# A change to a kernel

A Trainium2 kernel in raw Bass. Each change is traced through the code before it is run; then its result is given, and at the end why.

## The inputs

From the reference program:

~~~python
kernel_name = 'mk_macaron_d1_jaxref_r4_0d79b4'
~~~

The reference program's inputs, by name, type and shape:

~~~text
L0_attn_x: float32 [8, 512, 256]
L0_attn_Wk: float32 [64, 256]
L0_attn_bk: float32 [64]
L0_attn_Wv: float32 [256, 256]
L0_attn_bv: float32 [256]
L0_attn_Wq: float32 [64, 256]
L0_attn_bq: float32 [64]
L0_attn_gamma: float32 [256]
L0_attn_beta: float32 [256]
L0_ffn_wqkv: float32 [2, 256, 1536]
L0_ffn_q_scale: float32 [2, 64]
L0_ffn_k_scale: float32 [2, 64]
L0_ffn_wo: float32 [2, 512, 256]
L0_ffn_ln_g: float32 [2, 256]
L0_ffn_ln_b: float32 [2, 256]
L0_ffn_w1: float32 [2, 256, 1364]
L0_ffn_b1: float32 [2, 1364]
L0_ffn_w2: float32 [2, 682, 256]
L0_ffn_b2: float32 [2, 256]
~~~

## The kernel

This version passes the check below. Parts that the changes do not touch are left out, as marked.

~~~python
import numpy as np
import concourse.bass as bass
from concourse import mybir
from contextlib import ExitStack
F32 = mybir.dt.float32
F32R = mybir.dt.float32r
BF16 = mybir.dt.bfloat16
ALU = mybir.AluOpType
ACT = mybir.ActivationFunctionType
AX = mybir.AxisListType
P = 128
B, N, D = 8, 512, 256
DEPTH, HEADS, DH = 2, 8, 64
INNER = HEADS * DH
WINDOW = 128
HID = int(D * 4 * 2 / 3)
DS = 64
NT = N // P
KT = D // P
PAIRS = HEADS // 2
MT = -(-HID // P)
# ... lines 22 to 25 left out
LN_EPS = 1e-5
LAYERS = 2 * DEPTH
NLEV = 7
def build(nc, A, passes=2, do_ttt=True):
    ctx = ExitStack()
    with ctx:
        def sb(name, shape, dt=F32):
            return ctx.enter_context(nc.sbuf_tensor(name, shape, dt))
        credits = {}
        def sem(name, credit=1):
            made = ctx.enter_context(nc.semaphore(name))
            credits[id(made)] = (made, credit)
            return made
        def at(which, count):
            value = count + credits[id(which)][1]
            return max(value, 1) if isinstance(value, int) else value
        HL = 2
        Y = sb("Y", [P, B * NT, D])
# ... lines 44 to 50 left out
        b1 = sb("b1", [P, DEPTH, 2, MT])
        b2 = sb("b2", [P, DEPTH, D])
        ident = sb("ident", [P, P])
        maskb = sb("maskb", [P, 2, 2, WINDOW], BF16)
        small = sb("small", [P, 4])
        h = sb("h", [P, NT, D])
        hT = sb("hT", [P, HL, KT * (N + 1)], F32R)
# ... lines 58 to 72 left out
        rden = sb("rden", [P, HEADS])
        pT = sb("pT", [P, HEADS, 2, P])
        oT = sb("oT", [P, HL, PAIRS, P], F32R)
# ... lines 76 to 84 stand in the diff
        uT = sb("uT", [P, 2, MT, 2 * P])
        xb = sb("xb", [P, 2, D])
        rot_s = nc.dram_tensor("rot_scaled", (DEPTH, P, NT * 4 * DH), F32).ap()
# ... lines 88 to 90 left out
        bank = [ctx.enter_context(nc.psum_tensor(f"bank{i}", [P, 512], F32)) for i in range(8)]
        s_w = sem("weights_loaded", 0)
        s_const = sem("constants_ready", 0)
        s_settled = sem("settled", 0)
# ... lines 95 to 101 stand in the diff
        sqq, sqk = sem("sqq"), sem("sqk")
        rotq, rotk = sem("rotq"), sem("rotk")
        ssk_done, ssq_done = sem("ssk_done"), sem("ssq_done")
# ... lines 105 to 111 left out
        qt_hi, qt_lo, kt_hi, kt_lo, v_sb = sem("qt_hi"), sem("qt_lo"), sem("kt_hi"), sem("kt_lo"), sem("v_sb")
# ... lines 113 to 118 left out
        pt_sb = sem("pt_sb")
# ... lines 120 to 123 left out
        st_moved = [sem("st_moved0", 0), sem("st_moved1", 0)]
        st_done, mv_done, rs_done = sem("st_done"), sem("mv_done"), sem("rs_done")
        h2n_done = sem("h2n_done", 4)
        h2t_ps = sem("h2t_ps", 2)
        h2t_hi, h2t_lo = sem("h2t_hi"), sem("h2t_lo")
# ... lines 129 to 133 left out
        xf_done = sem("xf_done", 4)
        def settle(e):
            e.sem_inc(s_settled, 1)
        DP = D // 2
        def columns(buf, part, lo, n):
            return buf[:, part, :].rearrange("p (k c) -> p k c", k=KT)[:, :, lo:lo + n]
# ... lines 140 to 143 left out
        def idx(L, b, t):
            return 4 * b + (32 * L + t)
        def xt(buf, b, t):
            if isinstance(b, int):
                return buf[:, 4 * b + t, :]
            return buf[:, bass.ds(4 * b + t, 1), :].rearrange("p a d -> p (a d)")
        def xts(buf, b, t, k, lo, hi, p0=0, p1=P):
            if isinstance(b, int):
                return buf[p0:p1, 4 * b + t:4 * b + t + k, lo:hi]
            return buf[p0:p1, bass.ds(4 * b + t, k), lo:hi]
        s_pln = sem("variance_guarded")
# ... lines 155 to 162 left out
        def cut(ap, n):
            return ap.rearrange("p (a c) -> p a c", a=n)
# ... lines 165 to 179 left out
        def dve_entry(e):
            with e.Fori(0, B // 2) as bb:
                for i in range(2):
# ... lines 183 to 194 left out
                    for t in range(NT):
                        m = e.tensor_scalar(xt(Y, 2 * bb + i, t), x[:, t, :], mv0[:, i, t, 0:1], rs0[:, i, t:t + 1], ALU.subtract, ALU.mult)
                        m.then_inc(s_ln, 1)
                    e.wait_ge(s_ln, at(s_ln, 8 * bb + 4 * i + 4))
                    m = e.nop()
                    m.then_inc(xw_used[i], 1)
        def pool_entry(e):
            with e.Fori(0, B // 2) as bb:
                for i in range(2):
# ... lines 204 to 206 left out
                    e.tensor_scalar(va0[:, i, :], mv0[:, i, :, 1], LN_EPS, None, ALU.add).then_inc(s_va0, 1)
                    e.wait_ge(s_va0, at(s_va0, g + 1))
                    e.tensor_tensor(rs0[:, i, :], va0[:, i, :], small[:, 0:1].to_broadcast([P, NT]), ALU.pow).then_inc(s_rs0, 1)
        def sp_exit(e, ps):
            src = x_in if ps == 0 else x_out
            e.wait_ge(xf_done, at(xf_done, idx(DEPTH * ps + DEPTH - 1, B - 1, NT - 1) + 1))
            settle(e)
            with e.Fori(0, B // 2) as bb:
                for i in range(2):
                    e.wait_ge(xw_stored[i], at(xw_stored[i], 16 * bb + (64 * ps - 0)))
                    settle(e)
                    e.dma_start(xw[i], seq(src, 2 * bb + i)).then_inc(xw_loaded[i], 16)
# ... lines 219 to 225 left out
        def dve_exit(e, ps):
            with e.Fori(0, B // 2) as bb:
                for i in range(2):
# ... lines 229 to 231 left out
                    e.scalar_tensor_tensor(x, y, 0.5, x, ALU.mult, ALU.add).then_inc(xw_mixed[i], 1)
# ... lines 233 to 262 left out
        t_x, t_st, t_mv, t_va, t_rs = (two_sems("ttt_" + k) for k in ("x", "stats", "mv", "var", "rstd"))
# ... lines 264 to 272 left out
        def sp_mid(e):
            e.wait_ge(xf_done, at(xf_done, idx(DEPTH - 1, B - 1, NT - 1) + 1))
# ... lines 275 to 277 left out
            def store_y(bb, i):
                e.wait_ge(t_y[i], at(t_y[i], NT * bb + NT))
                settle(e)
                e.dma_start(seq(x_out, 2 * bb + i), Y[:, bass.ds(8 * bb + 4 * i, NT), :]).then_inc(xw_stored[i], 16)
# ... lines 282 to 298 left out
        T_DONE = sem("ttt_done")
# ... lines 300 to 313 left out
        def load_chunk(e, c):
# ... lines 315 to 317 left out
            if name == "wo":
                src = A["wo"][d].rearrange("(k p) n -> p k n", p=P)
                dst = staged(c, PAIRS * D).rearrange("p (k n) -> p k n", k=PAIRS)
            else:
                src = A[name][d, k * P:(k + 1) * P, :]
                dst = staged(c, 3 * INNER)
            e.dma_start(dst, src).then_inc(wp_loaded[c % 3], 16)
# ... lines 325 to 328 left out
            e.dma_start(wqkv_s[d], wqkv[:, :, :, :].rearrange("p k s n -> p (k s n)").bitcast(F32)).then_inc(wp_stored, 16)
            e.dma_start(w1_s[d], w1[:, :, :, :].rearrange("p k s n -> p (k s n)").bitcast(F32)).then_inc(wp_stored, 16)
            e.dma_start(wo_s[d], wo[:, :, :, :].rearrange("p s a n -> p (s a n)").bitcast(F32)).then_inc(wp_stored, 16)
# ... lines 332 to 356 stand in the diff
                view = wqkv_s[L % 2].rearrange("p (k s c n) -> p k s c n", k=KT, s=HL, c=3)
                for c, used in ((1, k_ps), (0, q_ps), (2, v_ps)):
                    e.wait_ge(used, at(used, 32 * L))
# ... lines 360 to 368 left out
                e.dma_start(w1[:, :, :, :].rearrange("p k s n -> p (k s n)").bitcast(F32), w1_s[dd]).then_inc(w1_loaded, 16)
                if L % DEPTH and dd == 0:
                    load_w2(L)
# ... lines 372 to 399 stand in the diff
            e.dma_start(b1[:, :, :, :].rearrange("p a b c -> p (a b c)"), A["b1"]).then_inc(w, 16)
            e.dma_start(ident[:, :], A["ident"]).then_inc(w, 16)
            e.dma_start(pick[:, :], A["pick"]).then_inc(w, 16)
            e.dma_start(t2[:, 0, :], A["mask"]).then_inc(w, 16)
            e.dma_start(h2[:, :, :].rearrange("p t d -> p (t d)"), A["rot"]).then_inc(w, 16)
# ... lines 405 to 411 left out
            for ps in range(passes):
                transformer(ps)
                if ps == 0 and do_ttt:
                    sp_mid(e)
                    e.wait_ge(T_DONE, at(T_DONE, 1))
# ... lines 417 to 421 left out
        def _(e):
            def A1(L, b, t):
                m = idx(L, b, t)
                minus_half = small[:, 0:1].to_broadcast([P, HEADS])
# ... lines 426 to 432 stand in the diff
                e.wait_ge(kr_step, at(kr_step, m + 1))
                e.wait_ge(rk_done, at(rk_done, m + 1))
                e.tensor_tensor(heads(kr), heads(kr), r[:, t, 0, :].unsqueeze(2).to_broadcast([P, HEADS, DH]), ALU.mult).then_inc(krot, 1)
                e.wait_ge(rotq, at(rotq, m + 1))
# ... lines 437 to 443 stand in the diff
                e.tensor_tensor(r[:, t, 1, :], ssg[:, 1, :], minus_half, ALU.pow).then_inc(rq_done, 1)
            def NP(L, b, t, j):
                n = idx(L, b, t)
                wide = 2 * WINDOW if t else WINDOW
                e.wait_ge(rden_done, at(rden_done, 4 * n + j + 1))
                e.tensor_tensor(pr[:, 2 * j:2 * j + 2, 0:wide], pr[:, 2 * j:2 * j + 2, 0:wide],
                                rden[:, 2 * j:2 * j + 2].unsqueeze(2).to_broadcast([P, 2, wide]), ALU.mult).then_inc(pn_done, 1)
            def XB(L, b, t):
                n, dd = idx(L, b, t), L % 2
                e.wait_ge(xa_done, at(xa_done, n + 1))
                e.wait_ge(xf_done, at(xf_done, n - 1))
# ... lines 455 to 464 stand in the diff
                    if prev:
# ... lines 466 to 472 stand in the diff
                LN(L, b, 1)
            def transformer(ps):
                A1(DEPTH * ps, 0, 0)
                for L in range(DEPTH * ps, DEPTH * ps + DEPTH):
                    first, last = L == DEPTH * ps, L == DEPTH * ps + DEPTH - 1
                    sequence(L, 0, None if first else (L - 1, B - 1), (L, 1))
                    for b in range(1, B - 1):
                        sequence(L, b, (L, b - 1), (L, b + 1))
                    sequence(L, B - 1, (L, B - 2), None if last else (L + 1, 0))
                for t in range(NT):
                    XB(L, B - 1, t)
            def rstd(i, count):
                e.wait_ge(t_mv[i], at(t_mv[i], count))
                settle(e)
                e.tensor_scalar(va0[:, i, :], mv0[:, i, :, 1], LN_EPS, None, ALU.add).then_inc(t_va[i], 1)
                e.wait_ge(t_va[i], at(t_va[i], count))
                e.tensor_tensor(rs0[:, i, :], va0[:, i, :], small[:, 0:1].to_broadcast([P, NT]), ALU.pow).then_inc(t_rs[i], 1)
# ... lines 490 to 493 left out
            def ttt(bb, more):
                for i in pair:
                    e.wait_ge(t_w[i], at(t_w[i], NT * bb))
                    e.wait_ge(t_y_ps[i], at(t_y_ps[i], NT * bb))
                    settle(e)
                    e.memset(state[i], 0.0).then_inc(T_ZERO[i], 1)
                for l in range(LV):
                    for i in pair:
# ... lines 502 to 504 left out
                        e.tensor_tensor(m_up[i][l % 2], n_up[i], tri[:, 5 + l:6 + l, :].to_broadcast([P, NT, P]), ALU.mult).then_inc(t_m[i], 1)
# ... lines 506 to 511 left out
            e.memset(small[:, 0:1], -0.5).then_inc(s_const, 1)
            e.memset(h[:, 0, 0:DP], 0.0)
            e.memset(hT[:, :, N:N + 1].bitcast(F32), 0.0)
            e.memset(small[:, 1:2], 1e-24).then_inc(s_const, 3)
# ... lines 516 to 521 left out
            for ps in range(passes):
                e.wait_ge(s_const, at(s_const, 8))
                transformer(ps)
                if ps == 0 and do_ttt:
                    e.wait_ge(xf_done, at(xf_done, idx(DEPTH - 1, B - 1, NT - 1) + 1))
                    e.memset(block_of(0, 2, 0, 2 * N)[64:P, :], 0.0)
                    e.memset(block_of(1, 2, 0, 2 * N)[64:P, :], 0.0).then_inc(T_ZERO0, 1)
# ... lines 529 to 533 left out
        def _(e):
            def A0(L, b, t):
                m = idx(L, b, t)
                e.wait_ge(ht_ps, at(ht_ps, m + 1))
                e.wait_ge(v_ps, at(v_ps, m - 2))
                e.activation(columns(hT, 0, t * P, P), cut(bank[2][:, 0:D], KT), ACT.Copy).then_inc(ht_hi, 1)
            def A1(L, b, t):
# ... lines 541 to 549 left out
                e.activation(v[:, t, :], bank[2][:, :], ACT.Copy).then_inc(v_sb, 1)
            def A2(L, b, t):
                m = idx(L, b, t)
                e.wait_ge(kt_ps, at(kt_ps, m + 1))
                e.wait_ge(s_ps, at(s_ps, 4 * m))
                e.activation(kT[:, 0, :, t % 2, :], cut(bank[0][:, :], PAIRS), ACT.Copy).then_inc(kt_hi, 1)
                e.wait_ge(qt_ps, at(qt_ps, m + 1))
                e.activation(qT[:, 0, :, t % 2, :], cut(bank[1][:, :], PAIRS), ACT.Copy).then_inc(qt_hi, 1)
            def S(L, b, t, j):
                n = idx(L, b, t)
# ... lines 560 to 563 left out
                for g in range(2):
                    hd = 2 * j + g
                    last = e.activation(pr[:, hd, 0:wide], pr[:, hd, 0:wide], ACT.Exp,
                                        bias=nb[:, hd:hd + 1], scale=-1.0, accum_out=den[:, hd:hd + 1])
                last.then_inc(exp_done, 1)
            def PT(L, b, t, j):
                n = idx(L, b, t)
# ... lines 571 to 573 left out
                e.activation(pT[:, 2 * j:2 * j + 2, 0:w, :],
                             bank[4 + j % 2][:, :].rearrange("p (h w c) -> p h w c", h=2, w=2)[:, :, 0:w, :], ACT.Copy).then_inc(pt_sb, 1)
            def O(L, b, t):
                n = idx(L, b, t)
                e.wait_ge(pv_ps, at(pv_ps, n + 1))
                e.wait_ge(wo_ps, at(wo_ps, n))
                e.activation(oT[:, 0, :, :].rearrange("p a c -> p (a c)"), bank[6][:, :], ACT.Copy).then_inc(o_hi, 1)
# ... lines 581 to 589 stand in the diff
                e.wait_ge(u_done, at(u_done, 12 * b + (96 * L + job - 1)))
                e.activation(gg[:, job % 2, :], bank[job % 4][:, 256:512], ACT.Gelu,
                             bias=b1[:, L % 2, 1, mt:mt + 1]).then_inc(gelu_done, 1)
            def sequence(L, b, prev, nxt):
                for t in range(NT):
                    ahead = (L, b, t + 1) if t < NT - 1 else nxt and (*nxt, 0)
                    ahead2 = (L, b, t + 2) if t < NT - 2 else nxt and (*nxt, t - 2)
                    for j in range(4):
                        S(L, b, t, j)
                    if ahead:
                        A1(*ahead)
                    for j in range(4):
                        PT(L, b, t, j)
                    O(L, b, t)
                    if ahead2:
# ... lines 605 to 618 stand in the diff
                A0(DEPTH * ps, 0, 1)
                A2(DEPTH * ps, 0, 0)
                for L in range(DEPTH * ps, DEPTH * ps + DEPTH):
                    first, last = L == DEPTH * ps, L == DEPTH * ps + DEPTH - 1
                    sequence(L, 0, None if first else (L - 1, B - 1), (L, 1))
                    for b in range(1, B - 1):
                        sequence(L, b, (L, b - 1), (L, b + 1))
                    sequence(L, B - 1, (L, B - 2), None if last else (L + 1, 0))
            def ttt(bb):
# ... lines 628 to 637 left out
                for i in pair:
                    e.wait_ge(t_kn_ps[i], at(t_kn_ps[i], bb + 1))
                    e.activation(kn[i].rearrange("p a c -> p (a c)"), bank[4 * i][:, 0:NT * DS], ACT.Copy, scale=-TTT_LR).then_inc(t_kn[i], 1)
                for l in range(LV):
                    for i in pair:
                        e.wait_ge(t_p_ps[i], at(t_p_ps[i], LV * bb + l + 1))
                        e.activation(mx[i].rearrange("p a c -> p (a c)"), bank[4 * i][:, :], ACT.Copy).then_inc(t_p[i], 1)
                for c in range(NT):
                    for i in pair:
                        e.wait_ge(t_e_ps[i], at(t_e_ps[i], NT * bb + c + 1))
                        e.activation(errT[i], bank[4 * i + 1][:, 0:D], ACT.Copy).then_inc(t_e[i], 1)
            e.wait_ge(s_const, at(s_const, 5))
            scaled = 0
            for c, (d, name, k) in enumerate(chunks):
# ... lines 652 to 661 left out
                e.activation(split_of(name, k, 0), staged(c, extent(name)), ACT.Copy).then_inc(wp_hi, 1)
            e.wait_ge(s_const, at(s_const, 8))
            for ps in range(passes):
                transformer(ps)
                if ps == 0 and do_ttt:
                    e.wait_ge(T_ZERO0, at(T_ZERO0, 1))
                    e.wait_ge(T_W, at(T_W, 16 * 5))
                    with e.Fori(0, B // 2) as bb:
                        ttt(bb)
        @block.tensor
        def _(e):
            def split_product(out, left, right, first=True, last=True):
                e.matmul(out, left[0], right[0], start=first, stop=False)
                e.matmul(out, left[0], right[1], start=False, stop=False)
# ... lines 676 to 686 stand in the diff
                e.wait_ge(ht_lo, at(ht_lo, m + 1))
                for i, (done, col) in enumerate(((k_ps, 1), (q_ps, 0), (v_ps, 2))):
                    if L and isinstance(b, int) and b == 0 and t == 0:
                        e.wait_ge(wqkv_loaded[col], at(wqkv_loaded[col], 32 * L))
                    e.wait_ge(nb_done, at(nb_done, 4 * (m - 1) + i + 1))
                    for k in range(KT):
                        mm = split_product(bank[i][:, :], [shifted(hT, s_, k, t * P, P) for s_ in range(HL)],
                                           [wqkv[:, k, s_, col * INNER:(col + 1) * INNER] for s_ in range(HL)],
                                           k == 0, k == KT - 1)
                    mm.then_inc(done, 1)
            def A2(L, b, t, i):
                m = idx(L, b, t)
                src, added, done = ((kr, krot, kt_ps), (qr, qrot, qt_ps))[i]
                e.wait_ge(added, at(added, m + 1))
                for p in range(PAIRS):
                    mm = e.transpose(bank[i][:, p * P:(p + 1) * P], src[:, p * P:(p + 1) * P], ident[:, :])
                mm.then_inc(done, 1)
            def S(L, b, t, half, more):
                n = idx(L, b, t)
                banks = (2 * half, 2 * half + 1)
                slots = slice(0, 2) if t else slice(0, 1)
# ... lines 708 to 717 left out
                for s_ in range(2):
                    p = 2 * half + s_
                    for i, (lq, lk) in enumerate(((0, 0), (0, 1), (1, 0))):
                        for g in range(2):
                            rows = slice(64 * g, 64 * g + 64)
# ... lines 723 to 725 left out
                                m.then_inc(s_ps, 1)
            def PT(L, b, t, j):
                n = idx(L, b, t)
# ... lines 729 to 736 stand in the diff
                                         pr[:, 2 * j + g, w * P:(w + 1) * P], ident[:, :])
                mm.then_inc(pt_ps, 1)
            def PV(L, b, t, j):
                n = idx(L, b, t)
                if j == 0:
                    e.wait_ge(o_lo, at(o_lo, n))
                e.wait_ge(pt_sb, at(pt_sb, 4 * n + j + 1))
                for g in range(2):
                    hd = 2 * j + g
                    ws = (0, 1) if t else (0,)
                    for w in ws:
                        tile = t if w == t % 2 else t - 1
                        mm = e.matmul(bank[6][64 * g:64 * g + 64, j * P:(j + 1) * P],
                                      v[:, tile, hd * DH:(hd + 1) * DH], pT[:, hd, w, :],
                                      start=(w == 0), stop=(w == ws[-1]))
                if j == 3:
                    mm.then_inc(pv_ps, 1)
            def WO(L, b, t):
                n = idx(L, b, t)
# ... lines 756 to 758 left out
                e.wait_ge(o_lo, at(o_lo, n + 1))
                for p in range(PAIRS):
                    mm = split_product(bank[3][:, 0:D], [oT[:, s_, p, :] for s_ in range(HL)],
# ... lines 762 to 771 stand in the diff
                                         h2[:, 2 * half + i, k * P:(k + 1) * P], ident[:, :])
                mm.then_inc(h2t_ps, 1)
            def W1(L, b, half, mt, more):
                job, n = 6 * half + mt, idx(L, b, 3)
                if L and job == 0:
                    e.wait_ge(w1_loaded, at(w1_loaded, 16 * L))
                if mt == 0:
                    e.wait_ge(h2t_lo, at(h2t_lo, 2 * b + (16 * L + half + 1)))
# ... lines 780 to 792 left out
                for g in range(2):
                    for k in range(KT):
                        mm = split_product(bank[job % 4][:, g * 256:(g + 1) * 256],
                                           [w1[:, k, s_, g * HP + mt * P:g * HP + (mt + 1) * P] for s_ in range(HL)],
                                           [shifted(h2T, s_, k, half * 2 * P, 2 * P) for s_ in range(HL)], k == 0, k == KT - 1)
                mm.then_inc(w1_ps, 1)
            def W2(L, b, t, lo, hi):
                n = idx(L, b, t)
                if lo == 0:
# ... lines 802 to 804 left out
                    e.wait_ge(xf_done, at(xf_done, n))
                for mt in range(lo, hi):
                    mm = e.matmul(bank[7][:, 0:D], uT[:, t // 2, mt, (t % 2) * P:(t % 2 + 1) * P],
                                  w2[:, mt, :], start=(mt == 0), stop=(mt == MT - 1))
                if hi == MT:
                    mm.then_inc(w2_ps, 1)
            def sequence(L, b, prev, nxt):
# ... lines 812 to 818 stand in the diff
                    S(L, b, t, 0, bool(nxt))
                    S(L, b, t, 1, bool(nxt))
                    fill(0)
                    if ahead:
                        A1(*ahead)
                    PT(L, b, t, 0)
                    PT(L, b, t, 1)
                    fill(1)
                    PT(L, b, t, 2)
                    PV(L, b, t, 0)
                    PT(L, b, t, 3)
                    for j in range(1, 4):
                        PV(L, b, t, j)
                    if ahead2:
                        A0(*ahead2)
                    if ahead:
                        A2(*ahead, 0)
                    fill(2)
# ... lines 837 to 843 stand in the diff
                    W1(L, b, 0, mt, bool(nxt))
                    if mt == 4:
                        H2T(L, b, 1)
                for mt in range(MT):
                    W1(L, b, 1, mt, bool(nxt))
            def transformer(ps):
                A0(DEPTH * ps, 0, 0)
                A1(DEPTH * ps, 0, 0)
                A0(DEPTH * ps, 0, 1)
                A2(DEPTH * ps, 0, 0, 0)
                A2(DEPTH * ps, 0, 0, 1)
                for L in range(DEPTH * ps, DEPTH * ps + DEPTH):
                    first, last = L == DEPTH * ps, L == DEPTH * ps + DEPTH - 1
                    sequence(L, 0, None if first else (L - 1, B - 1), (L, 1))
                    for b in range(1, B - 1):
                        sequence(L, b, (L, b - 1), (L, b + 1))
                    sequence(L, B - 1, (L, B - 2), None if last else (L + 1, 0))
                for t in range(NT):
                    W2(L, B - 1, t, 0, MT)
            def ttt(bb):
                for i in pair:
                    e.wait_ge(t_h[i], at(t_h[i], bb + 1))
                    e.wait_ge(t_e[i], at(t_e[i], NT * bb))
                    for k in range(KT):
                        for t in range(NT):
                            m = e.transpose(bank[4 * i + k][:, t * P:(t + 1) * P], hn[i][:, t, k * P:(k + 1) * P], ident[:, :])
# ... lines 870 to 941 left out
            for c, (d, name, k) in enumerate(chunks):
                if name == "w1":
                    e.wait_ge(wp_loaded[c % 3], at(wp_loaded[c % 3], 16 * (c // 3 + 1)))
                    raw = staged(c, extent(name))
                    for mt in range(2 * MT):
                        mm = e.matmul(bank[d][:, 12 * k + mt:12 * k + mt + 1], raw[:, mt * P:(mt + 1) * P], lnb[:, d, k:k + 1], start=True, stop=True)
                    mm.then_inc(wp_raw, 1)
# ... lines 949 to 957 left out
        def _(e):
            def A0(L, b, t):
                m = idx(L, b, t)
                e.wait_ge(ht_hi, at(ht_hi, m + 1))
                e.tensor_tensor(columns(hT, 1, t * P, P), cut(bank[2][:, 0:D], KT), columns(hT, 0, t * P, P), ALU.subtract).then_inc(ht_lo, 1)
            def A1(L, b, t):
# ... lines 964 to 968 left out
                for i, (squared, rotated, added, sums, summed, read) in enumerate((
# ... lines 970 to 973 left out
                    e.tensor_reduce(sums[:, :], sq[:, i, :].rearrange("p (h d) -> p h d", h=HEADS), AX.X, ALU.add).then_inc(summed, 1)
                    e.wait_ge(added, at(added, m))
                    e.tensor_tensor(t1[:, i, :].rearrange("p (h d) -> p h d", h=HEADS),
                                    bank[i][:, :].rearrange("p (h d) -> p h d", h=HEADS),
                                    rot[:, t, f:f + 1, :].to_broadcast([P, HEADS, DH]), ALU.mult)
                    e.tensor_tensor(heads(t2[:, i, :]), heads(bank[i][:, :])[:, :, ::-1, :],
                                    rot[:, t, f + 1:f + 2, :].to_broadcast([P, HEADS, DH]).rearrange("p h (c j) -> p h c j", c=2),
                                    ALU.mult).then_inc(rotated, 1)
                    if i == 0:
                        e.wait_ge(rotk, at(rotk, m + 1))
                        e.wait_ge(kt_ps, at(kt_ps, m))
                        e.tensor_tensor(kr, t1[:, 0, :], t2[:, 0, :], ALU.add).then_inc(kr_step, 1)
            def A2(L, b, t):
                m = idx(L, b, t)
                e.wait_ge(kt_hi, at(kt_hi, m + 1))
                e.tensor_tensor(kT[:, 1, :, t % 2, :], cut(bank[0][:, :], PAIRS), kT[:, 0, :, t % 2, :], ALU.subtract).then_inc(kt_lo, 1)
                e.wait_ge(qt_hi, at(qt_hi, m + 1))
                e.tensor_tensor(qT[:, 1, :, t % 2, :], cut(bank[1][:, :], PAIRS), qT[:, 0, :, t % 2, :], ALU.subtract).then_inc(qt_lo, 1)
            def S(L, b, t, j):
                n = idx(L, b, t)
                wide = 2 * WINDOW if t else WINDOW
                if j == 0:
                    e.wait_ge(rq_done, at(rq_done, n + 1))
# ... lines 997 to 1003 stand in the diff
                    m = e.tensor_tensor_reduce(pr[:, hd, 0:wide], bank[j][:, g * 256:g * 256 + wide], far,
                                               r[:, t, 1, place(hd):place(hd) + 1], FAR, ALU.add, ALU.min, nb[:, hd:hd + 1])
                m.then_inc(nb_done, 1)
            def R(L, b, t, j):
                n = idx(L, b, t)
# ... lines 1009 to 1011 left out
            def O(L, b, t):
                n = idx(L, b, t)
                e.wait_ge(o_hi, at(o_hi, n + 1))
                e.tensor_tensor(oT[:, 1, :, :].rearrange("p a c -> p (a c)"), bank[6][:, :],
                                oT[:, 0, :, :].rearrange("p a c -> p (a c)"), ALU.subtract).then_inc(o_lo, 1)
            def WO(L, b, t):
                n = idx(L, b, t)
                e.wait_ge(wo_ps, at(wo_ps, n + 1))
                e.tensor_tensor(xt(Y, b, t), bank[3][:, 0:D], xt(Y, b, t), ALU.add).then_inc(xa_done, 1)
# ... lines 1021 to 1059 stand in the diff
                if mt == 0:
                    e.wait_ge(w2_ps, at(w2_ps, idx(L, b, 0) + 2 * half - 2))
                e.scalar_tensor_tensor(uT[:, half, mt, :], bank[job % 4][:, 0:256], b1[:, L % 2, 0, mt:mt + 1],
                                       gg[:, job % 2, :], ALU.add, ALU.mult).then_inc(u_done, 1)
            def W2(L, b, t):
                n = idx(L, b, t)
                e.wait_ge(w2_ps, at(w2_ps, n + 1))
                e.wait_ge(xb_done, at(xb_done, n + 1))
                e.tensor_tensor(xt(Y, b, t), bank[7][:, 0:D], xb[:, t % 2, :], ALU.add).then_inc(xf_done, 1)
            def sequence(L, b, prev, nxt):
                for t in range(NT):
                    ahead = (L, b, t + 1) if t < NT - 1 else nxt and (*nxt, 0)
# ... lines 1072 to 1100 stand in the diff
                    U(L, b, 0, mt)
                    if mt == 1:
                        LN_moments(L, b, 1)
                    if mt == 2:
                        LN_apply(L, b, 1)
                    if mt == 4:
                        H2T(L, b, 1)
                for mt in range(MT):
                    U(L, b, 1, mt)
            def transformer(ps):
# ... lines 1111 to 1113 left out
                A2(DEPTH * ps, 0, 0)
                for L in range(DEPTH * ps, DEPTH * ps + DEPTH):
                    first, last = L == DEPTH * ps, L == DEPTH * ps + DEPTH - 1
                    sequence(L, 0, None if first else (L - 1, B - 1), (L, 1))
                    for b in range(1, B - 1):
                        sequence(L, b, (L, b - 1), (L, b + 1))
                    sequence(L, B - 1, (L, B - 2), None if last else (L + 1, 0))
                for t in range(NT):
                    W2(L, B - 1, t)
            def moments(i, src, count):
                for t in range(NT):
                    m = e.bn_stats(st0[:, i, t, :], src[t])
# ... lines 1126 to 1141 left out
            def ttt_input(bb, count):
# ... lines 1143 to 1145 left out
                def mix(i):
                    e.wait_ge(xw_loaded[i], at(xw_loaded[i], 16 * bb + 64 + 16))
                    e.scalar_tensor_tensor(x[i], whole(bb, i), 0.5, x[i], ALU.mult, ALU.add).then_inc(t_x[i], 1)
# ... lines 1149 to 1155 left out
                def second_norm():
                    for i in pair:
                        normalised(i, tiles(bb, i), hs[i], count + 2).then_inc(t_h[i], 1)
                    for i in pair:
                        e.wait_ge(t_h[i], at(t_h[i], bb + 1))
                        e.tensor_tensor(whole(bb, i), x[i], whole(bb, i), ALU.add).then_inc(t_x[i], 1)
# ... lines 1162 to 1169 left out
            def ttt(bb, more):
# ... lines 1171 to 1178 left out
                for i in pair:
# ... lines 1180 to 1187 left out
                    e.tensor_tensor(invT[i], n_up[i], tri[:, 4:5, :].to_broadcast([P, NT, P]), ALU.mult).then_inc(t_i[i], 1)
# ... lines 1189 to 1191 left out
                    e.tensor_tensor(invT[i], eye, invT[i], ALU.subtract).then_inc(t_i[i], 1)
# ... lines 1193 to 1197 left out
                for l in range(LV):
                    for i in pair:
                        if l < LV - 1:
                            e.wait_ge(t_i[i], at(t_i[i], TI * bb + 2 * l + 2 - (l > 0)))
                            e.wait_ge(t_i_ps[i], at(t_i_ps[i], (TI - 2) * bb + 2 * l + 1))
                            e.tensor_tensor(inv[i], inv[i], cut(bank[4 * i + 1][:, :], NT), ALU.subtract).then_inc(t_i[i], 1)
                        e.wait_ge(t_i[i], at(t_i[i], TI * bb + 2 * l + 2))
                        e.wait_ge(t_i_ps[i], at(t_i_ps[i], (TI - 2) * bb + 2 * l + 1 + (l < LV - 1)))
                        e.tensor_tensor(invT[i], invT[i], cut(bank[4 * i + 2][:, :], NT), ALU.subtract).then_inc(t_i[i], 1)
                for c in range(NT):
                    k = NT * bb + c
                    for i in pair:
                        e.wait_ge(t_r_ps[i], at(t_r_ps[i], k + 1))
                        e.wait_ge(t_v[i], at(t_v[i], bb + 1))
                        e.tensor_tensor(residue[i], bank[4 * i][:, 0:D], vt[i][:, c, :], ALU.subtract).then_inc(t_r[i], 1)
                    if more:
                        (mix if c < 2 else norm)(c % 2)
                    for i in pair:
                        e.wait_ge(t_w_ps[i], at(t_w_ps[i], k + 1))
                        e.tensor_tensor(state[i][0:DS, :], state[i][0:DS, :], bank[4 * i + 2][0:DS, 0:D], ALU.add).then_inc(t_w[i], 1)
                    for i in pair:
# ... lines 1219 to 1222 left out
                        e.tensor_tensor(yt, yt, bank[4 * i + 3][:, 0:D], ALU.add).then_inc(t_y[i], 1)
                if more:
                    second_norm()
                for i in pair:
                    e.wait_ge(t_y[i], at(t_y[i], NT * bb + NT))
                    settle(e)
                    moments(i, tiles(bb, i), 3 * bb + 3 + 2 * more)
                for i in pair:
                    e.wait_ge(xw_stored[i], at(xw_stored[i], 16 * bb + 16))
                    normalised(i, tiles(bb, i), tiles(bb, i), 3 * bb + 3 + 2 * more).then_inc(s_ln, 4)
            def scale_rot(d):
                for t in range(NT):
                    m = e.tensor_tensor(rot[:, t, :, :].rearrange("p f d -> p (f d)"), h2[:, t, :],
                                        t1[:, 0, d * 256:(d + 1) * 256], ALU.mult)
# ... lines 1237 to 1243 stand in the diff
            scaled = 0
            for c, (d, name, k) in enumerate(chunks):
                n, raw = extent(name), staged(c, extent(name))
                if name == "w1":
# ... lines 1248 to 1250 left out
                    e.tensor_scalar(raw, raw, lng[:, d, k:k + 1], None, ALU.mult).then_inc(wp_scaled, 1)
# ... lines 1252 to 1257 left out
                e.tensor_tensor(split_of(name, k, 1), raw, split_of(name, k, 0), ALU.subtract).then_inc(wp_lo, 1)
                if name == "w1" and k == 1:
                    for half in range(2):
                        src = bank[d][:, 12 * half:12 * half + 12]
                        e.tensor_tensor(b1[:, d, :, :].rearrange("p a b -> p (a b)"), b1[:, d, :, :].rearrange("p a b -> p (a b)"), src, ALU.add).then_inc(b1_step, 1)
# ... lines 1263 to 1266 left out
            for ps in range(passes):
                transformer(ps)
                if ps == 0 and do_ttt:
# ... lines 1270 to 1275 left out
                    e.nop().then_inc(T_DONE, 1)
# ... lines 1277 to 1280 left out
    half = np.arange(0, DH, 2, dtype=f)
# ... lines 1282 to 1296 left out
    before = np.where(j[:, :WINDOW] < i, f(FAR), f(0))
# ... lines 1298 to 1339 left out
def kernel(**inputs):
# ... lines 1341 to 1344 left out
    A = {n: nc.dram_tensor("in_" + n, a.shape, mybir.dt.from_np(a.dtype), kind="ExternalInput").ap() for n, a in arrays.items()}
    A["out"] = nc.dram_tensor("out", (B, N, D), F32, kind="ExternalOutput").ap()
# ... lines 1347 to 1349 left out
~~~

## The check

Each version is built for the chip and then run in the instruction-level simulator with its race detector on. The run must end, and the outputs must be finite and agree with the reference within bounds. A version can fail by a data race, a semaphore race, a deadlock, NaN or inf, wrong values, a read of memory that it has not written, or a refusal by the build. The simulator fills memory that was never written with NaN and refuses most reads of bytes that still belong to an earlier tile. The race detector takes semaphore waits and drains, with what follows from them, as order. Queue order serves between TensorE's matmuls and transposes, except in the row-tile case below; on another engine it does not order a compute instruction's write after an earlier compute instruction's read, whatever the distance. It also counts as data races, when nothing orders them, two engines on one PSUM bank and 32-partition quadrant, reads included; two matmuls from different row tiles of one tiling mode into one bank and quadrant; and two Pool instructions in which different Q7 cores both read or both write the same 16 partitions, the cores being counted from each operand's start partition. A wait on an engine's compute instruction covers its earlier compute instructions. Most reads of SBUF or PSUM bytes last written under another tensor's name are refused, padding included.

## Change 1, to the kernel above

~~~diff
--- before.py
+++ after.py
@@ -76,9 +76,10 @@
         h2 = sb("h2", [P, NT, D])
         h2T = sb("h2T", [P, HL, KT * (N + 1)], F32R)
         stt = sb("stt", [P, NT + 1, 24])
-        mv = sb("mv", [P, 2, NT, 2])
-        vare = sb("vare", [P, 2, 4])
-        rs = sb("rs", [P, 2, 4])
+        mv = sb("mv", [P, 2, 5, 2])
+        vare = sb("vare", [P, 2, 5])
+        rs = sb("rs", [P, 2, 5])
+        warm = sb("warm", [P, 2])
         lead = sb("lead", [P, 2])
         pick = sb("pick", [P, P])
         gg = sb("gg", [P, 2, 2 * P])
@@ -95,7 +96,6 @@
         s_ln = sem("pass_ln_done")
         s_lnst = sem("pass_ln_stats")
         kr_step = sem("kr_step")
-        ha_loaded = sem("ha_loaded", 0)
         ht_ps = sem("ht_ps")
         ht_hi, ht_lo = sem("ht_hi"), sem("ht_lo")
         q_ps, k_ps, v_ps = sem("q_ps"), sem("k_ps"), sem("v_ps")
@@ -332,25 +332,16 @@
         block = ctx.enter_context(nc.Block())
         @block.sync
         def _(e):
-            def load_h(L, b):
-                if L % 2 == 0:
-                    e.wait_ge(s_ln, at(s_ln, 32 * (L // 2) + 4 * b + 4))
-                    settle(e)
-                else:
-                    e.wait_ge(xf_done, at(xf_done, idx(L - 1, b, 3) + 1))
-                    settle(e)
-                e.wait_ge(ht_ps, at(ht_ps, idx(L, b, 0)))
-                settle(e)
-                e.dma_start(h[:, :, :], xts(Y, b, 0, NT, 0, D)).then_inc(ha_loaded, 16)
-            def move_stats(L, b, lo, hi, q):
-                e.wait_ge(st_done, at(st_done, idx(L, b, hi - 1) + 1))
-                settle(e)
-                e.dma_start(stt[1:P, lo:hi, 6:12], stt[0:P - 1, lo + 1:hi + 1, 18:24]).then_inc(q, 16)
-                e.dma_start(stt[0:P - 1, lo + 1:hi + 1, 12:18], stt[1:P, lo:hi, 0:6]).then_inc(q, 16)
-                if hi < NT:
-                    e.dma_start(stt[0:1, lo + 1:hi + 1, 6:12], stt[P - 1:P, lo + 1:hi + 1, 18:24]).then_inc(q, 16)
-                if hi > 2:
-                    e.dma_start(stt[P - 1:P, max(lo - 1, 1):hi, 12:18], stt[0:1, max(lo - 1, 1):hi, 0:6]).then_inc(q, 16)
+            def move_stats(L, b, t, q):
+                e.wait_ge(st_done, at(st_done, idx(L, b, t) + 1))
+                e.dma_start(stt[1:P, t, 6:12], stt[0:P - 1, t + 1, 18:24]).then_inc(q, 16)
+                e.dma_start(stt[0:P - 1, t + 1, 12:18], stt[1:P, t, 0:6]).then_inc(q, 16)
+                if t:
+                    e.dma_start(stt[P - 1:P, t, 12:18], stt[0:1, t, 0:6]).then_inc(q, 16)
+                if t in (0, 2):
+                    e.dma_start(stt[0:1, t + 1, 6:12], stt[P - 1:P, t + 1, 18:24]).then_inc(q, 16)
+                if t == 2:
+                    e.dma_start(stt[0:1, t, 6:12], stt[P - 1:P, t, 18:24]).then_inc(q, 16)
             def load_wqkv(L):
                 e.wait_ge(wp_stored, at(wp_stored, 16 * 6))
                 e.wait_ge(rot_stored, at(rot_stored, 32))
@@ -372,28 +363,23 @@
             def load_w2(L):
                 e.wait_ge(w2_ps, at(w2_ps, 32 * L))
                 e.dma_start(w2[:, :, :], A["w2"][L % 2].rearrange("(k p) n -> p k n", p=P)).then_inc(w2_loaded, 16)
-            def sequence(L, b, nxt, last=False):
-                move_stats(L, b, 0, 2, st_moved[0])
-                if nxt:
-                    load_h(*nxt)
+            def sequence(L, b, last=False):
+                move_stats(L, b, 0, st_moved[0])
+                move_stats(L, b, 1, st_moved[0])
                 if last and L + 1 < DEPTH * passes:
                     load_wqkv(L + 1)
-                move_stats(L, b, 2, 3, st_moved[0])
-                if L % 2 and isinstance(b, int) and b == 0:
+                move_stats(L, b, 2, st_moved[1])
+                if L % 2 and b == 0:
                     load_w2(L)
-                move_stats(L, b, 3, 4, st_moved[1])
+                move_stats(L, b, 3, st_moved[1])
                 if last and L + 1 < DEPTH * passes:
                     load_rest(L + 1)
             def transformer(ps):
-                load_h(DEPTH * ps, 0)
                 if ps == 0:
                     store_split(e, 0)
                 for L in range(DEPTH * ps, DEPTH * ps + DEPTH):
-                    sequence(L, 0, (L, 1))
-                    for b in range(1, B - 1):
-                        sequence(L, b, (L, b + 1))
-                    end = L == DEPTH * ps + DEPTH - 1
-                    sequence(L, B - 1, None if end else (L + 1, 0), True)
+                    for b in range(B):
+                        sequence(L, b, b == B - 1)
             w = s_w
             e.dma_start(lng[:, :, :], A["lng"]).then_inc(w, 16)
             e.dma_start(lnb[:, :, :], A["lnb"]).then_inc(w, 16)
@@ -426,7 +412,6 @@
                 def heads(ap):
                     return ap.rearrange("p (h d) -> p h d", h=HEADS)
                 e.wait_ge(ssk_done, at(ssk_done, m + 1))
-                settle(e)
                 e.tensor_scalar(ssg[:, 0, :], ssk[:, :], 1e-24, None, ALU.max).then_inc(guard_k, 1)
                 e.wait_ge(guard_k, at(guard_k, m + 1))
                 e.tensor_tensor(r[:, t, 0, :], ssg[:, 0, :], minus_half, ALU.pow).then_inc(rk_done, 1)
@@ -437,7 +422,6 @@
                 e.wait_ge(qt_ps, at(qt_ps, m))
                 e.tensor_tensor(qr, t1[:, 1, :], t2[:, 1, :], ALU.add).then_inc(qrot, 1)
                 e.wait_ge(ssq_done, at(ssq_done, m + 1))
-                settle(e)
                 e.tensor_scalar(ssg[:, 1, :], ssq[:, :], 1e-24, None, ALU.max).then_inc(guard_q, 1)
                 e.wait_ge(guard_q, at(guard_q, m + 1))
                 e.wait_ge(nb_done, at(nb_done, 4 * (m - 1)))
@@ -455,10 +439,10 @@
                 e.tensor_tensor(xb[:, t % 2, :], xt(Y, b, t), b2[:, dd, :], ALU.add).then_inc(xb_done, 1)
             def LN(L, b, half):
                 e.wait_ge(mv_done, at(mv_done, 2 * b + (16 * L + half + 1)))
-                settle(e)
-                e.tensor_scalar(vare[:, half, :], mv[:, half, :, 1], LN_EPS, None, ALU.add).then_inc(s_pln, 1)
+                w = 4 + half
+                e.tensor_scalar(vare[:, half, 0:w], mv[:, half, 0:w, 1], LN_EPS, None, ALU.add).then_inc(s_pln, 1)
                 e.wait_ge(s_pln, at(s_pln, 2 * b + (16 * L + half + 1)))
-                e.tensor_tensor(rs[:, half, :], vare[:, half, :], small[:, 0:1].to_broadcast([P, 4]), ALU.pow).then_inc(rs_done, 1)
+                e.tensor_tensor(rs[:, half, 0:w], vare[:, half, 0:w], small[:, 0:1].to_broadcast([P, w]), ALU.pow).then_inc(rs_done, 1)
             def sequence(L, b, prev, nxt):
                 for t in range(NT):
                     ahead = (L, b, t + 1) if t < NT - 1 else nxt and (*nxt, 0)
@@ -466,7 +450,7 @@
                         XB(*prev, t)
                     for j in range(4):
                         NP(L, b, t, j)
-                    if t == 3:
+                    if t == 2:
                         LN(L, b, 0)
                     if ahead:
                         A1(*ahead)
@@ -581,9 +565,12 @@
             def H2T(L, b, half):
                 e.wait_ge(h2t_ps, at(h2t_ps, 2 * b + (16 * L + half + 1)))
                 e.wait_ge(w1_ps, at(w1_ps, 12 * b + 96 * L))
-                if half == 0:
-                    e.activation(h2T[:, 0, N:N + 1], bank[5][:, 0:1], ACT.Copy)
-                e.activation(columns(h2T, 0, half * 2 * P, 2 * P), cut(bank[4][:, :], KT), ACT.Copy).then_inc(h2t_hi, 1)
+                c, src = (N, 0) if half == 0 else (N + 2 * P, P - 1)
+                e.activation(h2T[:, 0, c:c + 1], bank[5][:, src:src + 1], ACT.Copy)
+                lo = half * 2 * P
+                e.activation(columns(h2T, 0, lo, 2 * P), cut(bank[4][:, :], KT), ACT.Copy).then_inc(h2t_hi, 1)
+            def table(func):
+                e.activation(warm[:, 0:1], small[:, 0:1], func)
             def G(L, b, half, mt):
                 job = 6 * half + mt
                 e.wait_ge(w1_ps, at(w1_ps, 12 * b + (96 * L + job + 1)))
@@ -605,14 +592,16 @@
                         A0(*ahead2)
                     if ahead:
                         A2(*ahead)
-                    if t == 3:
+                    if t == 2:
                         H2T(L, b, 0)
+                table(ACT.Gelu)
                 for mt in range(MT):
                     G(L, b, 0, mt)
                     if mt == 4:
                         H2T(L, b, 1)
                 for mt in range(MT):
                     G(L, b, 1, mt)
+                table(ACT.Exp)
             def transformer(ps):
                 A0(DEPTH * ps, 0, 0)
                 A1(DEPTH * ps, 0, 0)
@@ -676,11 +665,13 @@
                 return e.matmul(out, left[1], right[0], start=False, stop=last)
             def A0(L, b, t):
                 m = idx(L, b, t)
-                if t == 0:
-                    e.wait_ge(ha_loaded, at(ha_loaded, 16 * b + (16 * 8 * L + 16)))
+                if L % 2 == 0:
+                    e.wait_ge(s_ln, at(s_ln, 32 * (L // 2) + 4 * b + t + 1))
+                else:
+                    e.wait_ge(xf_done, at(xf_done, idx(L - 1, b, t) + 1))
                 e.wait_ge(v_sb, at(v_sb, m))
                 for k in range(KT):
-                    mm = e.transpose(bank[2][:, k * P:(k + 1) * P], h[:, t, k * P:(k + 1) * P], ident[:, :])
+                    mm = e.transpose(bank[2][:, k * P:(k + 1) * P], xt(Y, b, t)[:, k * P:(k + 1) * P], ident[:, :])
                 mm.then_inc(ht_ps, 1)
             def A1(L, b, t):
                 m = idx(L, b, t)
@@ -729,8 +720,8 @@
                 bk = 4 + j % 2
                 e.wait_ge(pn_done, at(pn_done, 4 * n + j + 1))
                 e.wait_ge(pt_sb, at(pt_sb, 4 * n + j - 1))
-                if j == 0 and t == 0:
-                    e.wait_ge(h2t_lo, at(h2t_lo, 2 * b + 16 * L))
+                if j == 0 and t in (0, 3):
+                    e.wait_ge(h2t_lo, at(h2t_lo, 2 * b + 16 * L + (t == 3)))
                 for g in range(2):
                     for w in range(2 if t else 1):
                         mm = e.transpose(bank[bk][:, (2 * g + w) * P:(2 * g + w + 1) * P],
@@ -762,10 +753,12 @@
                                        [wo[:, s_, p, :] for s_ in range(HL)], p == 0, p == PAIRS - 1)
                 mm.then_inc(wo_ps, 1)
             def H2T(L, b, half):
-                e.wait_ge(h2n_done, at(h2n_done, 8 * b + (64 * L + 4 * half + 4)))
-                e.wait_ge(pt_sb, at(pt_sb, 4 * idx(L, b, 3) + 4))
+                e.wait_ge(h2n_done, at(h2n_done, 9 * b + (72 * L + 4 + 5 * half)))
+                e.wait_ge(pt_sb, at(pt_sb, 4 * idx(L, b, 2 + half) + 4))
                 if half == 0:
                     e.matmul(bank[5][:, 0:2], pick[:, :], lead[:, :], start=True, stop=True)
+                else:
+                    e.transpose(bank[5][:, 0:P], h2[:, 1, DP:D], ident[:, :])
                 for k in range(KT):
                     for i in range(2):
                         mm = e.transpose(bank[4][:, (2 * k + i) * P:(2 * k + i + 1) * P],
@@ -812,7 +805,7 @@
                 for t in range(NT):
                     ahead = (L, b, t + 1) if t < NT - 1 else nxt and (*nxt, 0)
                     ahead2 = (L, b, t + 2) if t < NT - 2 else nxt and (*nxt, t - 2)
-                    cuts = (0, 4, 4, 5, MT) if t < NT - 1 else (0, 0, 0, 0, MT)
+                    cuts = (0, 4, 4, 5, MT) if t < NT - 1 else (0, 3, 3, 3, MT)
                     def fill(k):
                         if prev and cuts[k] < cuts[k + 1]:
                             W2(*prev, t, cuts[k], cuts[k + 1])
@@ -837,7 +830,7 @@
                     if ahead:
                         A2(*ahead, 1)
                     WO(L, b, t)
-                    if t == 3:
+                    if t == 2:
                         H2T(L, b, 0)
                     fill(3)
                 for mt in range(MT):
@@ -997,7 +990,6 @@
                 e.wait_ge(s_ps, at(s_ps, 4 * n + j + 1))
                 e.wait_ge(pt_ps, at(pt_ps, 4 * (n - 1) + j + 1))
                 e.wait_ge(exp_done, at(exp_done, 4 * (n - 1) + j + 1))
-                settle(e)
                 far = maskb[:, t % 2, :, :].rearrange("p w k -> p (w k)")[:, 0:wide]
                 for g in range(2):
                     hd = 2 * j + g
@@ -1021,39 +1013,32 @@
             def H2T(L, b, half):
                 e.wait_ge(h2t_hi, at(h2t_hi, 2 * b + (16 * L + half + 1)))
                 lo = half * 2 * P
-                if half == 0:
-                    e.tensor_tensor(h2T[:, 1, N:N + 1], bank[5][:, 0:1], h2T[:, 0, N:N + 1], ALU.subtract)
+                c, src = (N, 0) if half == 0 else (N + 2 * P, P - 1)
+                e.tensor_tensor(h2T[:, 1, c:c + 1], bank[5][:, src:src + 1], h2T[:, 0, c:c + 1], ALU.subtract)
                 e.tensor_tensor(columns(h2T, 1, lo, 2 * P), cut(bank[4][:, :], KT), columns(h2T, 0, lo, 2 * P), ALU.subtract).then_inc(h2t_lo, 1)
             def halves(L, b, t):
                 n = idx(L, b, t)
                 e.wait_ge(xa_done, at(xa_done, n + 1))
-                settle(e)
                 e.bn_stats(stt[:, t, 0:6], xt(Y, b, t)[:, 0:DP])
                 e.bn_stats(stt[:, t + 1, 18:24], xt(Y, b, t)[:, DP:D]).then_inc(st_done, 1)
             def LN_moments(L, b, half):
-                dmas = 16 * (7, 3)[half]
+                dmas = 16 * (6, 8)[half]
                 e.wait_ge(st_moved[half], at(st_moved[half], dmas * b + (dmas * 8 * L + dmas)))
-                settle(e)
                 for i in range(2):
-                    t = 2 * half + i
-                    e.bn_aggr(mv[:, half, i, :], stt[:, t, 0:12])
-                for i in range(2):
-                    t = 2 * half + i
-                    m = e.bn_aggr(mv[:, half, 2 + i, :], stt[:, t + 1, 12:24])
+                    e.bn_aggr(mv[:, half, i, :], stt[:, 2 * half + i, 0:12])
+                for c, t in ((2, 2 * half), (3, 2 * half + 1)) + (((4, 1),) if half else ()):
+                    m = e.bn_aggr(mv[:, half, c, :], stt[:, t + 1, 12:24])
                 m.then_inc(mv_done, 1)
             def LN_apply(L, b, half):
                 e.wait_ge(mv_done, at(mv_done, 2 * b + (16 * L + half + 1)))
                 e.wait_ge(rs_done, at(rs_done, 2 * b + (16 * L + half + 1)))
                 e.wait_ge(h2t_ps, at(h2t_ps, 2 * b + (16 * L + half - 1)))
-                settle(e)
                 if half == 0:
                     e.tensor_tensor(lead[:, :], mv[:, 0, 0:2, 0], rs[:, 0, 0:2], ALU.mult)
-                for i in range(2):
-                    t = 2 * half + i
-                    for k in range(KT):
-                        c = 2 * k + i
-                        e.tensor_scalar(h2[:, t, k * DP:(k + 1) * DP], xt(Y, b, t)[:, k * DP:(k + 1) * DP],
-                                        mv[:, half, c, 0:1], rs[:, half, c:c + 1], ALU.subtract, ALU.mult).then_inc(h2n_done, 1)
+                for c, t, k in ((0, 2 * half, 0), (1, 2 * half + 1, 0), (2, 2 * half, 1), (3, 2 * half + 1, 1)) + (((4, 1, 1),) if half else ()):
+                    cols = slice(k * DP, (k + 1) * DP)
+                    e.tensor_scalar(h2[:, t, cols], xt(Y, b, t)[:, cols], mv[:, half, c, 0:1], rs[:, half, c:c + 1],
+                                    ALU.subtract, ALU.mult).then_inc(h2n_done, 1)
             def U(L, b, half, mt):
                 job = 6 * half + mt
                 e.wait_ge(gelu_done, at(gelu_done, 12 * b + (96 * L + job + 1)))
@@ -1072,29 +1057,27 @@
                     ahead2 = (L, b, t + 2) if t < NT - 2 else nxt and (*nxt, t - 2)
                     S(L, b, t, 0)
                     S(L, b, t, 1)
+                    if t == 3:
+                        H2T(L, b, 0)
                     R(L, b, t, 0)
                     S(L, b, t, 2)
                     R(L, b, t, 1)
                     S(L, b, t, 3)
                     R(L, b, t, 2)
                     R(L, b, t, 3)
-                    if t == 3:
+                    if t == 2:
                         LN_moments(L, b, 0)
                     if ahead:
                         A1(*ahead)
+                    if t == 2:
+                        LN_apply(L, b, 0)
                     O(L, b, t)
                     if ahead2:
                         A0(*ahead2)
-                    if t == 3:
-                        LN_apply(L, b, 0)
-                    if t < 3 and ahead:
+                    if ahead:
                         A2(*ahead)
                     WO(L, b, t)
                     halves(L, b, t)
-                    if t == 3:
-                        H2T(L, b, 0)
-                        if ahead:
-                            A2(*ahead)
                     if prev:
                         W2(*prev, t)
                 for mt in range(MT):
@@ -1237,7 +1220,7 @@
                 m.then_inc(rot_scaled, 1)
             e.wait_ge(s_const, at(s_const, 5))
             e.wait_ge(s_w, at(s_w, 16 * 9))
-            for cols in (stt[:, 0, 6:12], stt[:, NT, 12:18]):
+            for cols in (stt[:, 0, 6:12], stt[:, 2, 12:18], stt[:, NT, 12:18]):
                 e.bn_stats(cols, h[:, 0, 0:DP])
             e.tensor_copy(maskb[:, :, :, :].rearrange("p a w k -> p (a w k)"), t2[:, 0, :])
             scale_rot(1)
~~~

### Trace

1. Hunks in order.
- Buffers: `mv` to [P,2,5,2], `vare`/`rs` to [P,2,5], new `warm` [P,2].
- Semaphores: `ha_loaded` is gone.
- SP: `load_h` is gone. `move_stats` is per tile, with t=0,1 on `st_moved[0]` and t=2,3 on `st_moved[1]`. `sequence`/`transformer` lose `nxt`.
- Pool: `settle` removed in A1. LN uses width 4+half, and LN(0) moves to t==2.
- ACT: H2T writes an extra column in both halves, `table` is new, H2T(0) moves to t==2.
- PE: A0 reads Y with waits on `s_ln`/`xf_done`; PT waits at t 0 and 3; H2T has new counts and a transpose into bank 5; cuts at t=3 change.
- DVE: `settle` removed; H2T, LN_moments and LN_apply changed and reordered; one more initial `bn_stats` column.

2. Space and names. `mv` grows 16 bytes per partition, `vare` and `rs` 8 each, `warm` adds 8. No printed line still uses `load_h` or `ha_loaded`; left-out lines cannot be checked.

3. DMA counts. Move t=0 issues 2+1=3, t=1 issues 2+1=3, t=2 issues 2+1+1+1=5, t=3 issues 2+1=3. Totals are 6 and 8, matching `dmas = 16 * (6, 8)[half]`. At L=0, b=0 the waits are 96 and 128; at L=1, b=3 half 1 it is 128*3+1024+128 = 1536, twelve sequences. Every wait takes the full sum, so no partial completion passes it.

4. Are all stats moved before use? Half 0 aggregates slots 0 and 1 at 0:12, and slots 1 and 2 at 12:24.
- Row 0 of slot 1 at 6:12 comes from move 0; row 127 of slot 1 at 12:18 from move 1 (`stt[P - 1:P, t, 12:18]`, t=1).
- Row 127 of slot 2 at 12:18 needs tile 2's statistic, not yet made at t=2. The first time it holds the new initial `bn_stats` value, later the previous sequence's, so it is finite but wrong for token 255.
- Half 1 adds `((4, 1),)`, aggregating slot 2 again after move 2 has written `stt[P-1,2,12:18]`. Row 0 of slot 2 at 6:12 is also filled by move 2, and only half 1 reads it.

5. Does the provisional token 255 reach a product? Half 0 H2T puts k=1 columns at flat N+1 to N+256. The helper `shifted` is left out; the zero column `hT[:, :, N:N + 1]` and `lead` at N imply k=1 starts at N+lo. Half 0 W1 then reads N to N+255, half 1 reads N+256 to N+511. Half 1 rewrites c = N+2P = N+256 from `bank[5][:, 127]`, where the new transpose puts token 255. The two halves fit.

6. Can that rewrite race?
- `h2[:,1,DP:D]` is rewritten by LN_apply(1), which itself waits on `h2t_ps` only to 2b+16L. DVE already ran H2T(0) at t==3, waiting `h2t_hi`, which ACT raises after waiting half 0's `h2t_ps`. The half 0 transpose is therefore finished.
- The next b's LN_apply(0) overwrites this tile after DVE's H2T(1) waited half 1's `h2t_hi`, so the new PE read is finished too.
- ACT's second write at N+256 follows `h2t_ps` half 1, behind `h2n_done` 9, behind DVE's wait on ACT's first write. DVE's own second write to part 1 follows PE's wait on `h2t_lo` half 0 through the same chain.

7. Counts on `h2n_done`: 4 then 5 per sequence, 9 each, 72 per layer. PE waits 4 and 9 at b=0; at L=1, b=2 it waits 94 and 99. They agree.

8. stt overwrites. halves(2) follows LN_moments(0) in DVE order, and move 2 waits `st_done` for tile 2, which covers that read. halves(3) writes slot 3 at 0:6 and slot 4 at 18:24, bytes move 2 does not touch. The next sequence's halves(0) comes after both `st_moved` waits. DVE's later rewrites after its own aggregates are covered by its `mv_done` waits, not by queue order.

9. Banks 4 and 5. PE H2T(0) waits `pt_sb` through t=2, so ACT's reads of both are complete. PT at t=3 waits `h2t_lo` 2b+16L+1, the DVE instruction after both bank reads; DVE had waited ACT's `h2t_hi`. Half 1 waits `pt_sb` through t=3, and the next t=0 PT waits `h2t_lo` 2b+16L. No two engines are left unordered there.

10. Is there a cycle at t=2? DVE: R, LN_moments (SP moves 0 and 1, from earlier halves), A1(3), LN_apply (Pool rs), O. Pool: NP, LN, then A1, so `rs_done` needs only `mv_done`. PE WO(2) waits `o_lo`, then H2T(0); ACT H2T(0) follows its A2(3). At t=3 DVE runs S(0), S(1), then H2T(0); PE issued H2T(0) before S(3), and PT(3,0) waits afterwards. PE fill(0) at t=3 waits `xf_done` n, raised by DVE's W2(prev,2) at the end of t=2, whose inputs PE has already issued. No cycle appears.

11. SP ordering. In a last sequence `load_wqkv` waits k, q and v at 32(L+1). PE finishes A1(L,7,3) during t=2, needing at most moves 0 and 1, both issued earlier. `load_w2` at L odd, b=0 waits W2(L-1,7,3), finished in PE's t=3 fills without move 3. Neither blocks forever.

12. The direct Y read. At L=0, b=0, t=0 PE waits `s_ln` 1, raised by that tile's `tensor_scalar`. At L=2, b=0, t=0 it waits 33, met at 36 after `then_inc(s_ln, 4)`, which covers all four tiles. At L=1, b=5, t=2 it waits `xf_done` 23, that tile's W2. The next writer of that tile is WO, which waits `wo_ps`, issued on PE after A0. The slice is fp32 [128,128], as `h` was.

13. Split W2 at t=3: cuts (0,3,3,3,6) give 0..2 then 3..5, with start at 0 and stop at 5 in bank 7. Other tiles were already split with PE work between, and each bank has its own zero region (the Trainium skill's PSUM page). Lines 802-804 are left out.

14. `table` reads `small[:, 0:1]`, set by Pool before the `s_const` wait of 8, and writes `warm`, which nobody reads. Gelu to Exp: ACT's waits on `u_done` cover the earlier ACT write. Exp to the next Gelu: `nb_done` at t=1 follows DVE's wait on `exp_done` from after the Exp. The default bias for Gelu and Exp is the builder's matter; no printed line shows it refused.

15. Pool width 5: all five `mv[:,1]` entries are written before `mv_done`. `vare` reuse follows `s_pln` and, a sequence later, `mv_done` behind DVE's `rs_done` wait. Removed `settle` calls only increment a semaphore; each wait beside them remains, and no printed line waits on it.

16. Weighing: no fault was found. The riskiest new access is the second write of `h2[:, 1, DP:D]` with its extra bank 5 transpose; DVE's `h2t_hi` wait in H2T(0) and PE's `pt_sb` wait close it. Residual doubt lies in left-out lines and the bias default. The forecast is a pass.

Verdict before the run: it passes the check (chance of passing: 83 in 100).

### Result

The version failed with a data race.

~~~text
PsumBankConflict: PSUM bank conflict (core 0): PE WRITE(bank2) and the earlier DVE READ(bank2) both use PSUM bank 2, partitions 0-31, and nothing orders them: the earlier instruction is DVE instruction #3499 and engine PE is only synchronized with DVE instructions through #3498.
Prior Instruction I-40755 : DVE TensorTensor wait:S[ttt_w_ps0]>=17 out=[dt.float32@t2_set:[[1024, 64], [1, 256]]] in=[dt.float32@t2_set:[[1024, 64], [1, 256]], dt.float32@bank2_set:[[512, 64], [1, 256]]] op=AluOpType.add  update:S[ttt_w0]++1
Current Instruction I-23692 :  PE Matmult wait:S[v_sb]>=65 out=[dt.float32@bank2_set:[[512, 128], [1, 128]]] in=[dt.float32@ident_set:[[128, 128], [1, 128]], dt.float32@Y_set:[[8192, 128], [1, 128]]] start_tensor_calc=True stop_tensor_calc=True is_transpose=True tile_size=(128, 128) tile_position=(0, 0) 
~~~

## Trying a fix

The PE instruction writes bank 2 after `v_sb`>=65, so m is 64: `A0(2, 0, 0)`. The DVE instruction, under `ttt_w_ps0`>=17, has k = 15: the final `state[0]` update reading bank 2. Formerly SP waited for `T_DONE` before `load_h`, so `ha_loaded` placed this transpose after every DVE bank read in `ttt`. The new `s_ln` line asks for only 33. The 32 entry increments plus the first `then_inc(s_ln, 4)`, at bb = 0, make 36, long before the last chunk. Step 12 checked Y only, not the bank. A repair must order `A0` behind that read. The 64th count comes from the final normalisation of bb = 3, after every DVE bank read in `ttt`. The line serves all tiles of L = 2; L = 0 keeps its per-tile count.

~~~diff
--- before.py
+++ after.py
@@ -667,5 +667,5 @@
                 m = idx(L, b, t)
                 if L % 2 == 0:
-                    e.wait_ge(s_ln, at(s_ln, 32 * (L // 2) + 4 * b + t + 1))
+                    e.wait_ge(s_ln, at(s_ln, 32 * (L // 2) + (32 if L else 4 * b + t + 1)))
                 else:
                     e.wait_ge(xf_done, at(xf_done, idx(L - 1, b, t) + 1))
~~~

The count 64 is reachable: 32 from entry and 4 for each of eight sequences in `ttt`. DVE reaches it with no need of an instruction PE issues in the second pass, so no cycle arises. A wait on that last increment covers DVE's earlier instructions, the named read included, and `ht_ps` carries the order to ACT. No buffer or count elsewhere changes. The remaining risk is another order that `T_DONE` once supplied in left-out lines, or a later fault hidden by this one; a pass is likelier. Chance of passing: 82 in 100.

The patched version passed the check.

The run confirms the count of 64 as a cure: it orders PE's write behind the DVE read, though the version was not run on a chip. It also holds the transpose behind the last trip's final normalisation, giving up any overlap there; a final-count wait on `ttt_w0`, added beside the old `s_ln` count, would be narrower for the reported pair, but was not run. That the old chain covered every DVE bank read in `ttt` rests partly on the lines left out before the `T_DONE` nop.

## Why change 1 failed

The rule is the check's own: two engines on one PSUM bank and 32-partition quadrant must be ordered, whatever the data. Before the change, that order rode on a wait made by a third engine, SP, ahead of its staging DMA.

A chip would be exposed too: the Trainium skill's PSUM page says that a TensorE write and a VectorE read of one bank and quadrant raise `PSUM_COLLISION` when they overlap.

The trace in hindsight. Step 12 checked the new operand `Y` but not the output, `bank[2]`, nor what else the removed `ha_loaded` wait carried. Step 2 treated `load_h` and `ha_loaded` only as names no longer used, and step 9 examined banks 4 and 5 alone.

Step 15's claim that each wait beside a removed `settle` remains is false for `load_h`: its SP waits on `s_ln`, `xf_done` and `ht_ps` were deleted with it, and PE's A0 took over only `s_ln` and `xf_done`.

The printed code shows the gap: SP's `T_DONE` wait stood between the two passes, and no printed PE line replaced it. Step 16 ranked another access as riskiest, so its pass left the phase change unweighed. The DMA totals of 6 and 8, the 9 per sequence on `h2n_done`, and the 1536, 94, 99 and 23 recount correctly.

To carry over. When a staging DMA is removed and its consumer waits on the producer's counter instead, list every wait that the DMA's issuer made beforehand and check at each phase change that the new wait still orders the consumer's output bank against its earlier readers and writers on other engines, not only its input data.
